# A change to a kernel

A Trainium2 kernel in Tile. Each change is traced through the code before it is run; then its result is given, and at the end why.

## The inputs

From the reference program:

~~~python
kernel_name = 'mk_decoder_preln_d2_seqx_r8_4de48b'
~~~

The reference program's inputs, by name, type and shape:

~~~text
x: float32 [64, 64, 256]
ctx_512: float32 [64, 64, 64]
L0_attn_norm_scale: float32 [256]
L0_attn_in_proj_w: float32 [256, 1284]
L0_attn_conv_weight: float32 [4, 512]
L0_attn_conv_bias: float32 [512]
L0_attn_A_log: float32 [4]
L0_attn_dt_bias: float32 [4]
L0_attn_D: float32 [512]
L0_attn_out_proj_w: float32 [512, 256]
L0_xattn_Wq: float32 [2048, 256]
L0_xattn_w_kc_q: float32 [16, 128, 192]
L0_xattn_w_kc_kv: float32 [16, 128, 64]
L0_xattn_W_qr: float32 [16, 192, 64]
L0_xattn_W_kr: float32 [16, 64, 64]
L0_xattn_Wo: float32 [256, 2048]
L0_ffn_Wr: float32 [256, 7]
L0_ffn_br: float32 [7]
L0_ffn_gate_bias: float32 [7]
L0_ffn_Wup: float32 [7, 256, 256]
L0_ffn_bup: float32 [7, 256]
L0_ffn_Wgate: float32 [7, 256, 256]
L0_ffn_bgate: float32 [7, 256]
L0_ffn_Wdown: float32 [7, 256, 256]
L0_ffn_bdown: float32 [7, 256]
L0_ffn_Wsu: float32 [256, 256]
L0_ffn_bsu: float32 [256]
L0_ffn_Wsg: float32 [256, 256]
L0_ffn_bsg: float32 [256]
L0_ffn_Wsd: float32 [256, 256]
L0_ffn_bsd: float32 [256]
L1_attn_time_decay: float32 [256]
L1_attn_time_first: float32 [256]
L1_attn_time_mix_key: float32 [1, 1, 256]
L1_attn_time_mix_value: float32 [1, 1, 256]
L1_attn_time_mix_receptance: float32 [1, 1, 256]
L1_attn_Wk: float32 [256, 256]
L1_attn_Wv: float32 [256, 256]
L1_attn_Wr: float32 [256, 256]
L1_attn_Wo: float32 [256, 256]
L1_ffn_gate_w: float32 [64, 256]
L1_ffn_mask_up_w: float32 [8, 256, 8]
L1_ffn_gate_proj_w: float32 [8, 176, 256]
L1_ffn_up_proj_w: float32 [8, 176, 256]
L1_ffn_down_proj_w: float32 [8, 256, 176]
L1_ffn_inv_map: int32 [8, 8]
~~~

## The kernel

This version passes the check below. Parts that the changes do not touch are left out, as marked.

~~~python
import concourse.bass as bass
import concourse.tile as tile
from concourse import mybir
F32 = mybir.dt.float32
I32 = mybir.dt.int32
AF = mybir.ActivationFunctionType
ALU = mybir.AluOpType
AX = mybir.AxisListType
PSUM = bass.MemoryType.PSUM
P = 128
D = 256
TB = 512
NT = TB // P
S = 64
NB = TB // S
NBLK = 8
STAGES = (0, 1, 2, 3, 4, 5)
# ... lines 18 to 20 left out
NEG = -1e38
def bc(ap, axis, n):
    ap = ap.unsqueeze(axis)
    shape = list(ap.shape)
    shape[axis] = n
    return ap.to_broadcast(shape)
class Net:
    def __init__(self, tc, io):
        self.tc, self.nc, self.io = tc, tc.nc, io
        self.wpools = {}
    def pool(self, name, side, bufs=1):
# ... lines 32 to 34 left out
    def setup(self):
        nc, io = self.nc, self.io
        self.cp = self.tc.alloc_tile_pool(name="const", bufs=1, side="left")
# ... lines 38 to 40 left out
        self.ident = self.cp.tile([P, P], F32, name="ident")
# ... lines 42 to 48 left out
    def mm(self, shape, name):
        return self.pp.tile(shape, F32, tag="mm", bufs=8 - 2 * self.n_big, name=name)
    def big(self, shape, name):
        return self.pp.tile(shape, F32, tag="big", bufs=self.n_big, name=name)
# ... lines 53 to 55 left out
    def stats(self, wk, blk):
        nc = self.nc
        st = wk.tile([P, NT, 6], F32, tag="ln_st", bufs=2, name="ln_st")
        mv = wk.tile([P, NT, 2], F32, tag="ln_mv", bufs=2, name="ln_mv")
# ... lines 60 to 64 left out
        rs = wk.tile([P, NT], F32, tag="ln_rs", bufs=2, name="ln_rs")
        nc.gpsimd.tensor_tensor(rs, ve, self.mhalf, ALU.pow)
        return mv, rs
    def neg_mean_times(self, wk, mv, rs, tag="ln_nm"):
        nm = wk.tile([P, NT], F32, tag=tag, bufs=2, name=tag)
# ... lines 70 to 76 left out
    def transposed(self, h):
        out = []
        for c in range(2):
            ps = self.mm([P, TB], "hT_ps")
# ... lines 81 to 84 left out
    def ln_T(self, wk, blk, eng):
        nc = self.nc
        mv, rs = self.stats(wk, blk)
        nm = self.neg_mean_times(wk, mv, rs)
        h = self.norm(wk, blk, rs, nm, eng)
        ps = self.transposed(h)
        hT = wk.tile([P, 2, TB], F32, tag="hT", bufs=2, name="hT")
        nc.scalar.copy(hT[:, 0], ps[0])
        nc.vector.tensor_copy(hT[:, 1], ps[1])
        return hT
    def add_to_x(self, n, ps):
        self.nc.vector.tensor_add(self.x[:, n], self.x[:, n], ps)
    def w_ssm(self, side):
        nc, io = self.nc, self.io
# ... lines 99 to 105 left out
        w["U"] = wp.tile([P, P], F32, name="ssm_U")
        self.load(w["U"], io["c_U"])
        w["L"] = wp.tile([P, P], F32, name="ssm_L")
# ... lines 109 to 117 left out
        for c in range(2):
            nc.vector.tensor_scalar(w["in"][:, c], w["in"][:, c], w["ns"][:, c:c + 1], None, ALU.mult)
        return w
    def softplus(self, wk, dt, raw):
# ... lines 122 to 126 left out
        nc.vector.scalar_tensor_tensor(ab, raw, -1.0, raw, ALU.mult, ALU.min)
        nc.scalar.activation(e, ab, AF.Exp)
        nc.vector.tensor_scalar(d, e, 2.0, None, ALU.add)
        nc.vector.reciprocal(d, d)
        nc.vector.tensor_mul(s, e, d)
        nc.vector.tensor_mul(z, s, s)
        nc.vector.tensor_scalar(p, z, 1.0 / 17, None, ALU.mult)
        for k in (15, 13, 11, 9, 7, 5, 3):
            nc.vector.scalar_tensor_tensor(p, p, 1.0 / k, z, ALU.add, ALU.mult)
# ... lines 136 to 142 stand in the diff
        r2 = wk.tile([P, NT], F32, tag="r2", bufs=2, name="r2")
        nc.vector.tensor_mul(r2, rs, rs)
        nc.vector.tensor_mul(r2, r2, mv[:, :, 1])
        nc.vector.tensor_scalar(r2, r2, RMS_EPS, None, ALU.add)
        rr = wk.tile([P, NT], F32, tag="rr", bufs=2, name="rr")
        nc.gpsimd.tensor_tensor(rr, r2, self.mhalf, ALU.pow)
        nc.vector.tensor_mul(rr, rr, rs)
        nr = self.neg_mean_times(wk, mv, rr, "ln_nr")
        h = self.norm(wk, blk, rr, nr, nc.gpsimd)
        r1 = wk.tile([P, NT], F32, tag="r1", bufs=2, name="r1")
        nc.vector.tensor_scalar(r1, rs, 1.0, None, ALU.add)
        ps = self.transposed(h)
        hT = wk.tile([P, 2, TB], F32, tag="hT", bufs=2, name="hT")
        nc.scalar.copy(hT[:, 0], ps[0])
        nc.vector.tensor_copy(hT[:, 1], ps[1])
        for t in range(NT):
            n = blk * NT + t
            nc.gpsimd.tensor_scalar(self.x[:, n], self.x[:, n], r1[:, t:t + 1], nm[:, t:t + 1], ALU.mult, ALU.add)
        def proj(col):
            ps = self.mm([P, TB], "proj")
            for c in range(2):
                te.matmul(ps, w["in"][:, c, col:col + P], hT[:, c], start=c == 0, stop=c == 1)
            return ps
        pdt = self.mm([P, NT, 4], "pdt")
        for t in range(NT):
            for c in range(2):
                te.matmul(pdt[:, t], hT[:, c, t * P:(t + 1) * P], w["in"][:, c, 1024:1028], start=c == 0, stop=c == 1)
        raw = wk.tile([P, NT, 4], F32, tag="raw", bufs=2, name="raw")
        nc.vector.tensor_add(raw, pdt, bc(w["dtb"], 1, NT))
        dt = wk.tile([P, NT, 4], F32, tag="dt", bufs=2, name="dt")
        self.softplus(wk, dt, raw)
        la = wk.tile([P, NT, 4], F32, tag="la", bufs=2, name="la")
        nc.vector.tensor_mul(la, dt, bc(w["A"], 1, NT))
        bT = wk.tile([P, TB], F32, tag="bT", bufs=2, name="bT")
# ... lines 177 to 185 stand in the diff
            nc.scalar.activation(acc, px, AF.Identity, bias=w["cb"][:, q:q + 1], scale=w["cw"][:, 3, q:q + 1])
            for k in (2, 1, 0):
                m = 3 - k
                nc.vector.scalar_tensor_tensor(acc[:, :, m:], px[:, :, :S - m], w["cw"][:, k, q:q + 1], acc[:, :, m:], ALU.mult, ALU.add)
            nc.scalar.activation(xs[:, q], acc.rearrange("p b s -> p (b s)"), AF.Silu)
# ... lines 191 to 224 stand in the diff
        w["q"] = wp.tile([P, 2, 16, S], F32, name="xa_q")
        w["vo"] = wp.tile([P, 8, D], F32, name="xa_vo")
        w["cos"] = wp.tile([P, S], F32, name="xa_cos")
        self.load(w["cos"], self.io["c_cos"])
        w["sin"] = wp.tile([P, S], F32, name="xa_sin")
        self.load(w["sin"], self.io["c_sin"])
        return w
    def prep_xattn(self, wk, w, g):
# ... lines 233 to 240 stand in the diff
        for c in range(2):
            self.load(kq[:, c], io["xa_kcqT"][c * 96:(c + 1) * 96, hs])
        qr = get("qr", [S, 4, 192])
        self.load(qr, io["xa_qrT"][:, hs])
        kr = get("kr", [S, 4, S])
        self.load(kr, io["xa_krT"][:, hs])
        kv = get("kv", [P, 4, S])
        self.load(kv, io["L0_xattn_w_kc_kv"].rearrange("h k d -> k h d")[:, hs])
        wo = get("wo", [P, 4, D])
        self.load(wo, io["xa_WoT"].rearrange("(h k) o -> k h o", k=P)[:, hs])
        py = self.mm([96, 2, 4, S], "xp_py")
        for j in range(4):
            for c in range(2):
                te.matmul(py[:, c, j], qr[:, j, c * 96:(c + 1) * 96], kr[:, j], start=True, stop=True)
        y = get("y", [96, 2, 4, S])
        nc.vector.tensor_copy(y, py)
        pz = self.mm([P, 4, S], "xp_pz")
        for j in range(4):
            for c in range(2):
                te.matmul(pz[:, j], kq[:, c, j], y[:, c, j], start=c == 0, stop=c == 1)
        z = get("z", [P, 4, S])
        nc.vector.tensor_copy(z, pz)
        pw = self.mm([P, 2, 4, S], "xp_pw")
        for j in range(4):
            for c in range(2):
                te.matmul(pw[:, c, j], wq[:, j, c * P:(c + 1) * P], z[:, j], start=True, stop=True)
        nc.vector.tensor_copy(w["q"][:, :, hs], pw)
        pv = self.mm([P, 2, D], "xp_pv")
        for j in range(4):
            te.matmul(pv[(j % 2) * S:(j % 2 + 1) * S, j // 2], kv[:, j], wo[:, j], start=True, stop=True)
        nc.vector.tensor_copy(w["vo"][:, 2 * g:2 * g + 2], pv)
    def xattn_kv(self, wk, w, blk):
        nc, te = self.nc, self.nc.tensor
        cv = self.io["ctx_512"].rearrange("b t d -> t b d")[:, blk * NB:(blk + 1) * NB]
        c2 = wk.tile([P, NB, S], F32, tag="c2", bufs=2, name="c2")
        for j in range(2):
            self.load(c2[j * S:(j + 1) * S], cv)
        a = wk.tile([P, NB, S], F32, tag="kva", bufs=1, name="kva")
        b = wk.tile([P, NB, S], F32, tag="kvb", bufs=1, name="kvb")
        nc.gpsimd.tensor_mul(a, c2, bc(w["cos"], 1, NB))
        hf = S // 2
        nc.gpsimd.tensor_mul(b[:, :, :hf], c2[:, :, hf:], bc(w["sin"][:, :hf], 1, NB))
        nc.gpsimd.tensor_mul(b[:, :, hf:], c2[:, :, :hf], bc(w["sin"][:, hf:], 1, NB))
        kv = wk.tile([P, NB, P], F32, tag="kv", bufs=2, name="kv")
        nc.gpsimd.memset(kv, 0.0)
        for j in range(2):
            r = slice(j * S, (j + 1) * S)
            nc.gpsimd.tensor_add(kv[r, :, r], a[r], b[r])
        ps = self.big([P, NB, P], "kvT_ps")
        for i in range(NB):
            te.transpose(ps[:, i], kv[:, i], self.ident)
# ... lines 292 to 338 stand in the diff
        w = dict(pool=wp)
        w["r"] = wp.tile([P, 2, 7], F32, name="moe_r")
        self.load(w["r"], io["L0_ffn_Wr"].rearrange("(c p) e -> p c e", p=P))
        for n, src in (("br", "L0_ffn_br"), ("gb", "L0_ffn_gate_bias"), ("rank", "c_rank")):
# ... lines 343 to 346 left out
        w["bu"], w["bg"] = vec[:, 0:16], vec[:, 16:32]
        w["bd"] = wp.tile([8, D], F32, name="moe_bd")
        self.load(w["bd"][0:7], io["L0_ffn_bdown"])
        self.load(w["bd"][7:8], io["L0_ffn_bsd"].unsqueeze(0))
        for n, a, b in (("u", "L0_ffn_Wup", "L0_ffn_Wsu"), ("g", "L0_ffn_Wgate", "L0_ffn_Wsg"), ("d", "L0_ffn_Wdown", "L0_ffn_Wsd")):
            w[n] = wp.tile([P, 8, 2, D], F32, name="moe_" + n)
# ... lines 353 to 356 left out
    def moe_route(self, wk, w, hT):
        nc, te, v = self.nc, self.nc.tensor, self.nc.vector
# ... lines 359 to 365 left out
        gate, bg, eq, oh, mask, s1 = t("gate"), t("bg"), t("eq"), t("oh"), t("mask"), t("s1", [P, NT])
        v.tensor_add(gate, pl[:, :, 0:7], bc(w["br"], 1, NT))
        v.tensor_add(bg, gate, bc(w["gb"], 1, NT))
        for k in range(2):
# ... lines 370 to 374 left out
            if k == 0:
                v.scalar_tensor_tensor(bg, mask, -3e38, bg, ALU.mult, ALU.add)
        v.tensor_add(mask, mask, oh)
        v.tensor_scalar(mask, mask, BIG, -BIG, ALU.mult, ALU.add)
        v.tensor_add(gate, gate, mask)
        v.tensor_reduce(s1, gate, AX.X, ALU.max)
        v.tensor_sub(gate, gate, bc(s1, 2, 7))
        nc.scalar.activation(gate, gate, AF.Exp)
        v.tensor_reduce(s1, gate, AX.X, ALU.add)
        v.reciprocal(s1, s1)
        pr = t("pr", [P, NT, 8])
        v.memset(pr[:, :, 7], 1.0)
        v.tensor_mul(pr[:, :, 0:7], gate, bc(s1, 2, 7))
        pt = self.mm([8, TB], "prT_ps")
        for i in range(NT):
            te.transpose(pt[:, i * P:(i + 1) * P], pr[:, i], self.ident)
# ... lines 391 to 427 stand in the diff
        w = dict(pool=wp)
        for n in "kvro":
            w[n] = wp.tile([P, 2, D], F32, name="wkv_" + n)
            self.load(w[n], io["L1_attn_W" + n].rearrange("(c p) n -> p c n", p=P))
# ... lines 432 to 434 left out
        nc.scalar.activation(w["td"], w["td"], AF.Exp)
        nc.vector.tensor_scalar(w["td"], w["td"], -1.0, None, ALU.mult)
        w["tdp"] = wp.tile([P, 2, NB, S + 1], F32, name="wkv_tdp")
        nc.vector.memset(w["tdp"], 0.0)
        for c in range(2):
# ... lines 440 to 468 stand in the diff
            return t
        def proj(n, t):
            ps = self.big([P, 2, TB], "p" + n)
            for m in range(2):
# ... lines 473 to 487 stand in the diff
        e1s, e2s, ev = padded("e1s", 0.0), padded("e2s", 0.0), padded("ev", 0.0)
        _, e1 = plain("e1")
        _, e2 = plain("e2")
        for c in range(2):
            q = slice(c * NB, (c + 1) * NB)
            td, tf = w["td"][:, c:c + 1], w["tf"][:, c:c + 1]
            v.scalar_tensor_tensor(e1s[:, q, 1:], mp[:, q], td, mc[:, q], ALU.add, ALU.subtract)
            v.scalar_tensor_tensor(e1[:, q], k[:, q], tf, mp[:, q], ALU.add, ALU.max)
            v.scalar_tensor_tensor(e2[:, q], k[:, q], tf, e1[:, q], ALU.add, ALU.subtract)
        gp.tensor_sub(e1, mp, e1)
        gp.tensor_sub(e2s[:, :, 1:], k, mc)
        for t in (e1s[:, :, 1:], e2s[:, :, 1:], e1, e2):
            nc.scalar.activation(t, t, AF.Exp)
        gp.tensor_mul(ev[:, :, 1:], e2s[:, :, 1:], vs)
        num = wk.tile([P, NQ, S + 1], F32, tag="wk_num", bufs=1, name="wk_num")
        den = wk.tile([P, NQ, S + 1], F32, tag="wk_den", bufs=1, name="wk_den")
        v.tensor_tensor_scan(flat(den), flat(e1s), flat(e2s), 0.0, ALU.mult, ALU.add)
        v.tensor_tensor_scan(flat(num), flat(e1s), flat(ev), 0.0, ALU.mult, ALU.add)
        _, dn = plain("dn")
        o, ov = plain("o", 2)
        v.tensor_mul(dn, e1, den[:, :, :S])
        v.tensor_add(dn, dn, e2)
        v.reciprocal(dn, dn)
        gp.tensor_mul(ov, e1, num[:, :, :S])
        gp.tensor_mul(e2, e2, vs)
# ... lines 513 to 522 stand in the diff
        wp = self.pool("w_gqa", side)
        w = dict(pool=wp)
# ... lines 525 to 543 stand in the diff
        self.load(c1, ctx.rearrange("b t d -> (b t) d").rearrange("(n p) d -> p n d", p=P)[:, blk * NT:(blk + 1) * NT])
# ... lines 545 to 551 stand in the diff
                gp.tensor_copy(vb[r, i, :, j, 0:8], c2[r, i].rearrange("p (q j d) -> p q j d", j=2, d=8)[:, :, j])
        pk = self.mm([S, TB], "pk")
        for t in range(NT):
            te.transpose(pk[:, t * P:(t + 1) * P], c1[:, t], self.ident)
        kT = wk.tile([S, TB], F32, tag="kT", bufs=2, name="kT")
# ... lines 557 to 605 stand in the diff
        w = dict(pool=wp)
        w["r"] = wp.tile([P, 2, S], F32, name="ffn_r")
        self.load(w["r"], io["ffn_rT"].rearrange("(c p) e -> p c e", p=P))
        w["gu"] = wp.tile([P, 8, 2, 352], F32, name="ffn_gu")
        w["d"] = wp.tile([88, 8, 2, D], F32, name="ffn_d")
        for g in range(8):
            self.load(w["gu"][:, g], io["ffn_guT"][g].rearrange("(c p) n -> p c n", p=P))
# ... lines 613 to 615 left out
        w["mgu"] = wp.tile([S, 8, 352], F32, name="ffn_mgu")
        idx = wp.tile([S, S], I32, name="ffn_idx")
        self.load(idx, io["L1_ffn_inv_map"].rearrange("g s -> (g s)").partition_broadcast(S))
        w["at"] = wp.tile([S, S], F32, name="ffn_at")
# ... lines 620 to 623 left out
        v.tensor_copy(w["at"], idx)
        v.tensor_scalar(neg, w["at"], 0.0, float(S), ALU.is_lt, ALU.mult)
        v.tensor_add(w["at"], w["at"], neg)
        v.tensor_scalar(w["at"], w["at"], 0.0, S - 1.0, ALU.max, ALU.min)
        v.tensor_scalar(w["at"], w["at"], row, None, ALU.is_equal)
        return w
    def prep_ffn(self, w):
        for g in range(8):
            ps = self.mm([S, 352], "mgu_ps")
            for c in range(2):
                self.nc.tensor.matmul(ps, w["mu"][:, g, c], w["gu"][:, g, c], start=c == 0, stop=c == 1)
            self.nc.vector.tensor_copy(w["mgu"][:, g], ps)
    def ffn_route(self, wk, w, hT):
        nc, te, v, gp = self.nc, self.nc.tensor, self.nc.vector, self.nc.gpsimd
        def t(n, s, bufs=2):
            return wk.tile(s, F32, tag="fr_" + n, bufs=bufs, name="fr_" + n)
        pl = self.mm([P, NT, S], "pl")
        for i in range(NT):
            for c in range(2):
                te.matmul(pl[:, i], hT[:, c, i * P:(i + 1) * P], w["r"][:, c], start=c == 0, stop=c == 1)
        s1, sc = t("s1", [P, NT]), t("sc", [P, NT, S])
        v.tensor_reduce(s1, pl, AX.X, ALU.max)
        v.tensor_sub(sc, pl, bc(s1, 2, S))
        nc.scalar.activation(sc, sc, AF.Exp)
        v.tensor_reduce(s1, sc, AX.X, ALU.add)
        v.reciprocal(s1, s1)
        v.tensor_mul(sc, sc, bc(s1, 2, S))
        m8, rest = t("m8", [P, NT, 8]), t("rest", [P, NT, S])
        for i in range(NT):
            v.max(m8[:, i], sc[:, i])
            v.match_replace(rest[:, i], m8[:, i], sc[:, i], 0.0)
        v.tensor_sub(sc, sc, rest)
        pt = self.mm([S, TB], "weT_ps")
        for i in range(NT):
            te.transpose(pt[:, i * P:(i + 1) * P], sc[:, i], self.ident)
        weT = t("weT", [S, TB])
        nc.scalar.copy(weT, pt)
        pf = self.mm([P, NT, S], "pf")
        for i in range(NT):
            te.matmul(pf[:, i], weT[:, i * P:(i + 1) * P], w["at"], start=True, stop=True)
        fl, z = t("fl", [P, NT * 8, 8]), t("z", [P, NT * 8, 8])
        v.tensor_copy(fl.rearrange("p (n g) s -> p n (g s)", g=8), pf)
        sca, mx = t("sca", [P, NT * 8]), t("mx", [P, NT * 8])
        v.tensor_reduce(sca, fl, AX.X, ALU.add)
        v.tensor_scalar(z, fl, 0.0, -1e9, ALU.is_equal, ALU.mult)
        v.tensor_add(fl, fl, z)
        v.tensor_reduce(mx, fl, AX.X, ALU.max)
        v.tensor_sub(fl, fl, bc(mx, 2, 8))
        nc.scalar.activation(fl, fl, AF.Exp)
        v.tensor_reduce(mx, fl, AX.X, ALU.add)
        v.reciprocal(mx, mx)
        v.tensor_mul(fl, fl, bc(mx, 2, 8))
        pm = self.mm([S, TB], "smT_ps")
        for i in range(NT):
            te.transpose(pm[:, i * P:(i + 1) * P], fl[:, i * 8:(i + 1) * 8].rearrange("p g s -> p (g s)"), self.ident)
# ... lines 679 to 716 stand in the diff
        for p in range(6):
            if p < 5:
# ... lines 719 to 733 stand in the diff
        self.cp.release()
def host_layout(inputs):
    import numpy as np
    a = {k: np.ascontiguousarray(np.asarray(v)) for k, v in inputs.items()}
# ... lines 738 to 743 left out
    def cols(*vs):
        return np.ascontiguousarray(np.concatenate([v.reshape(-1, P) for v in vs]).T)
# ... lines 746 to 761 left out
    same = (i[:, None] // S) == (i[None] // S)
# ... lines 763 to 781 left out
    arrays, io = {}, {}
    for name, a in host_layout(inputs).items():
        arrays[f"in_{name}_dram"] = a
        io[name] = nc.dram_tensor(f"in_{name}_dram", a.shape, mybir.dt.from_np(a.dtype), kind="ExternalInput").ap()
# ... lines 786 to 790 left out
~~~

## The check

Each version is built for the chip and then run in the instruction-level simulator with its race detector on. The run must end, and the outputs must be finite and agree with the reference within bounds. A version can fail by a data race, a semaphore race, a deadlock, NaN or inf, wrong values, a read of memory that it has not written, or a refusal by the build. The simulator fills memory that was never written with NaN and refuses most reads of bytes that still belong to an earlier tile. Tile gives a tile its slot at its first write; tiles of one tag take their slots in the order in which the code first writes them, while other ready work may be reordered; a deadlock over slots is found when the kernel is built.

## Change 1, to the kernel above

~~~diff
--- before.py
+++ after.py
@@ -136,7 +136,7 @@
         nc.vector.scalar_tensor_tensor(p, p, 1.0, s, ALU.add, ALU.mult)
         nc.vector.tensor_scalar(d, raw, 0.0, None, ALU.max)
         nc.vector.scalar_tensor_tensor(dt, p, 2.0, d, ALU.mult, ALU.add)
-    def ssm_block(self, wk, w, blk):
+    def ssm_front(self, wk, w, blk):
         nc, te = self.nc, self.nc.tensor
         mv, rs = self.stats(wk, blk)
         nm = self.neg_mean_times(wk, mv, rs)
@@ -177,9 +177,9 @@
         cT = wk.tile([P, TB], F32, tag="cT", bufs=2, name="cT")
         nc.scalar.copy(bT, proj(1028))
         nc.vector.tensor_copy(cT, proj(1156))
-        sg = wk.tile([P, 4, TB], F32, tag="sg", bufs=1, name="sg")
+        sg = wk.tile([P, 4, TB], F32, tag="sg", bufs=2, name="sg")
         xs = wk.tile([P, 4, TB], F32, tag="xs", bufs=2, name="xs")
-        g2 = wk.tile([P, 4, TB], F32, tag="g2", bufs=1, name="g2")
+        g2 = wk.tile([P, 4, TB], F32, tag="g2", bufs=2, name="g2")
         for q in range(4):
             px = proj(512 + q * P).rearrange("p (b s) -> p b s", s=S)
             acc = wk.tile([P, NB, S], F32, tag="acc", bufs=2, name="acc")
@@ -191,34 +191,40 @@
         for q in range(4):
             nc.scalar.activation(sg[:, q], proj(q * P), AF.Silu)
             nc.vector.scalar_tensor_tensor(g2[:, q], xs[:, q], w["D"][:, q:q + 1], sg[:, q], ALU.mult, ALU.mult)
-        for t in range(NT):
-            tok = slice(t * P, (t + 1) * P)
-            pcb = self.mm([P, P], "pcb")
-            te.matmul(pcb, bT[:, tok], cT[:, tok], start=True, stop=True)
-            cbm = wk.tile([P, P], F32, tag="cbm", bufs=2, name="cbm")
-            nc.vector.tensor_mul(cbm, pcb, w["U"])
-            ul = wk.tile([P, 4, P], F32, tag="ul", bufs=2, name="ul")
-            nc.gpsimd.tensor_mul(ul, bc(w["U"], 1, 4), bc(la[:, t], 2, P))
-            pld = self.mm([P, 4, P], "pld")
-            te.matmul(pld, w["L"], ul, start=True, stop=True)
-            m = wk.tile([P, 4, P], F32, tag="m", bufs=2, name="m")
-            nc.scalar.activation(m, pld, AF.Exp)
-            nc.gpsimd.tensor_mul(m, m, bc(cbm, 1, 4))
-            pxt = self.mm([P, 4, P], "pxt")
-            for q in range(4):
-                te.transpose(pxt[:, q], xs[:, q, tok], self.ident)
-            xdt = wk.tile([P, 4, P], F32, tag="xdt", bufs=2, name="xdt")
-            nc.vector.tensor_mul(xdt, pxt, bc(dt[:, t], 2, P))
-            py = self.mm([P, 4, P], "py")
-            for q in range(4):
-                te.matmul(py[:, q], xdt[:, q], m[:, q], start=True, stop=True)
-            y = wk.tile([P, 4, P], F32, tag="y", bufs=2, name="y")
-            nc.vector.tensor_mul(y, py, sg[:, :, tok])
-            nc.gpsimd.tensor_add(y, y, g2[:, :, tok])
-            po = self.mm([P, D], "po")
-            for q in range(4):
-                te.matmul(po, y[:, q], w["out"][:, q], start=q == 0, stop=q == 3)
-            self.add_to_x(blk * NT + t, po)
+        return dict(la=la, dt=dt, bT=bT, cT=cT, sg=sg, xs=xs, g2=g2)
+    def ssm_mix(self, wk, w, f, blk, t, st):
+        nc, te = self.nc, self.nc.tensor
+        tok = slice(t * P, (t + 1) * P)
+        pcb = self.mm([P, P], "pcb")
+        te.matmul(pcb, f["bT"][:, tok], f["cT"][:, tok], start=True, stop=True)
+        cbm = wk.tile([P, P], F32, tag="cbm", bufs=2, name="cbm")
+        nc.vector.tensor_mul(cbm, pcb, w["U"])
+        ul = wk.tile([P, 4, P], F32, tag="ul", bufs=2, name="ul")
+        nc.gpsimd.tensor_mul(ul, bc(w["U"], 1, 4), bc(f["la"][:, t], 2, P))
+        pld = self.mm([P, 4, P], "pld")
+        te.matmul(pld, w["L"], ul, start=True, stop=True)
+        m = st["m"] = wk.tile([P, 4, P], F32, tag="m", bufs=2, name="m")
+        nc.scalar.activation(m, pld, AF.Exp)
+        nc.gpsimd.tensor_mul(m, m, bc(cbm, 1, 4))
+        pxt = self.mm([P, 4, P], "pxt")
+        for q in range(4):
+            te.transpose(pxt[:, q], f["xs"][:, q, tok], self.ident)
+        xdt = st["xdt"] = wk.tile([P, 4, P], F32, tag="xdt", bufs=2, name="xdt")
+        nc.vector.tensor_mul(xdt, pxt, bc(f["dt"][:, t], 2, P))
+    def ssm_scan(self, wk, w, f, blk, t, st):
+        nc, te = self.nc, self.nc.tensor
+        tok = slice(t * P, (t + 1) * P)
+        py = self.mm([P, 4, P], "py")
+        for q in range(4):
+            te.matmul(py[:, q], st["xdt"][:, q], st["m"][:, q], start=True, stop=True)
+        y = st["y"] = wk.tile([P, 4, P], F32, tag="y", bufs=2, name="y")
+        nc.vector.tensor_mul(y, py, f["sg"][:, :, tok])
+        nc.gpsimd.tensor_add(y, y, f["g2"][:, :, tok])
+    def ssm_out(self, wk, w, f, blk, t, st):
+        po = self.mm([P, D], "po")
+        for q in range(4):
+            self.nc.tensor.matmul(po, st["y"][:, q], w["out"][:, q], start=q == 0, stop=q == 3)
+        self.add_to_x(blk * NT + t, po)
     def w_xattn(self, side):
         wp = self.pool("w_xattn", side)
         w = dict(pool=wp)
@@ -233,8 +239,7 @@
         nc, te, io = self.nc, self.nc.tensor, self.io
         hs = slice(4 * g, 4 * g + 4)
         def get(name, shape):
-            t = wk.tile(shape, F32, tag="xp_" + name, bufs=2, name="xp_" + name)
-            return t
+            return wk.tile(shape, F32, tag="xp_" + name, bufs=1, name="xp_" + name)
         wq = get("wq", [P, 4, D])
         self.load(wq, io["L0_xattn_Wq"].rearrange("(h k) c -> k h c", k=P)[:, hs])
         kq = get("kq", [96, 2, 4, P])
@@ -292,47 +297,53 @@
         kvT = wk.tile([P, NB, P], F32, tag="kvT", bufs=2, name="kvT")
         nc.scalar.copy(kvT, ps)
         return kv, kvT
-    def xattn_block(self, wk, w, blk):
+    def xattn_front(self, wk, w, blk):
         nc, te = self.nc, self.nc.tensor
         kv, kvT = self.xattn_kv(wk, w, blk)
         hT = self.ln_T(wk, blk, nc.vector)
         wq = w["q"].rearrange("p c h d -> p c (h d)")
-        qT = wk.tile([P, 8, TB], F32, tag="qT", bufs=1, name="qT")
+        qT = wk.tile([P, 8, TB], F32, tag="qT", bufs=2, name="qT")
         for hp in range(8):
             ps = self.mm([P, TB], "q_ps")
             for c in range(2):
                 te.matmul(ps, wq[:, c, hp * P:(hp + 1) * P], hT[:, c], start=c == 0, stop=c == 1)
             (nc.scalar.copy if hp % 2 else nc.vector.tensor_copy)(qT[:, hp], ps)
-        for t in range(NT):
-            sc = self.big([P, 16, S], "sc")
-            for hp in range(8):
-                for j in range(2):
-                    i = 2 * t + j
-                    te.matmul(sc[j * S:(j + 1) * S, 2 * hp:2 * hp + 2], qT[:, hp, i * S:(i + 1) * S], kvT[:, i], start=True, stop=True)
-            mx = wk.tile([P, 16], F32, tag="mx", bufs=2, name="mx")
-            nc.vector.tensor_reduce(mx, sc, AX.X, ALU.max)
-            p = wk.tile([P, 16, S], F32, tag="p", bufs=2, name="p")
-            nc.vector.tensor_sub(p, sc, bc(mx, 2, S))
-            nc.scalar.activation(p, p, AF.Exp)
-            sm = wk.tile([P, 16], F32, tag="sm", bufs=2, name="sm")
-            nc.vector.tensor_reduce(sm, p, AX.X, ALU.add)
-            nc.vector.reciprocal(sm, sm)
-            nc.gpsimd.tensor_mul(p, p, bc(sm, 2, S))
-            pt = self.big([P, 8, P], "pt")
-            for hp in range(8):
-                te.transpose(pt[:, hp], p[:, 2 * hp:2 * hp + 2].rearrange("p h t -> p (h t)"), self.ident)
-            pT = wk.tile([P, 8, P], F32, tag="pT", bufs=2, name="pT")
-            nc.scalar.copy(pT, pt)
-            cT = wk.tile([P, 8, P], F32, tag="ctxT", bufs=2, name="ctxT")
+        return dict(kv=kv, kvT=kvT, qT=qT)
+    def xattn_scores(self, wk, w, f, blk, t, st):
+        nc, te = self.nc, self.nc.tensor
+        sc = self.big([P, 16, S], "sc")
+        for hp in range(8):
             for j in range(2):
-                r = slice(j * S, (j + 1) * S)
-                pc = self.mm([P, 8, S], "pc")
-                te.matmul(pc, kv[:, 2 * t + j], pT[:, :, r], start=True, stop=True)
-                (nc.scalar.copy if j else nc.vector.tensor_copy)(cT[:, :, r], pc)
-            po = self.mm([P, D], "po")
-            for hp in range(8):
-                te.matmul(po, cT[:, hp], w["vo"][:, hp], start=hp == 0, stop=hp == 7)
-            self.add_to_x(blk * NT + t, po)
+                i = 2 * t + j
+                te.matmul(sc[j * S:(j + 1) * S, 2 * hp:2 * hp + 2], f["qT"][:, hp, i * S:(i + 1) * S], f["kvT"][:, i], start=True, stop=True)
+        mx = wk.tile([P, 16], F32, tag="mx", bufs=2, name="mx")
+        nc.vector.tensor_reduce(mx, sc, AX.X, ALU.max)
+        p = st["p"] = wk.tile([P, 16, S], F32, tag="p", bufs=2, name="p")
+        nc.vector.tensor_sub(p, sc, bc(mx, 2, S))
+        nc.scalar.activation(p, p, AF.Exp)
+        sm = wk.tile([P, 16], F32, tag="sm", bufs=2, name="sm")
+        nc.vector.tensor_reduce(sm, p, AX.X, ALU.add)
+        nc.vector.reciprocal(sm, sm)
+        nc.gpsimd.tensor_mul(p, p, bc(sm, 2, S))
+    def xattn_turn(self, wk, w, f, blk, t, st):
+        pt = self.big([P, 8, P], "pt")
+        for hp in range(8):
+            self.nc.tensor.transpose(pt[:, hp], st["p"][:, 2 * hp:2 * hp + 2].rearrange("p h t -> p (h t)"), self.ident)
+        pT = st["pT"] = wk.tile([P, 8, P], F32, tag="pT", bufs=2, name="pT")
+        self.nc.scalar.copy(pT, pt)
+    def xattn_values(self, wk, w, f, blk, t, st):
+        nc, te = self.nc, self.nc.tensor
+        cT = st["cT"] = wk.tile([P, 8, P], F32, tag="ctxT", bufs=2, name="ctxT")
+        for j in range(2):
+            r = slice(j * S, (j + 1) * S)
+            pc = self.mm([P, 8, S], "pc")
+            te.matmul(pc, f["kv"][:, 2 * t + j], st["pT"][:, :, r], start=True, stop=True)
+            (nc.scalar.copy if j else nc.vector.tensor_copy)(cT[:, :, r], pc)
+    def xattn_out(self, wk, w, f, blk, t, st):
+        po = self.mm([P, D], "po")
+        for hp in range(8):
+            self.nc.tensor.matmul(po, st["cT"][:, hp], w["vo"][:, hp], start=hp == 0, stop=hp == 7)
+        self.add_to_x(blk * NT + t, po)
     def w_moe(self, side):
         wp = self.pool("w_moe", side)
         io = self.io
@@ -391,37 +402,43 @@
         prT = t("prT", [8, TB])
         v.tensor_copy(prT, pt)
         return pr, prT
-    def moe_block(self, wk, w, blk):
-        nc, te = self.nc, self.nc.tensor
-        hT = self.ln_T(wk, blk, nc.gpsimd)
+    def moe_front(self, wk, w, blk):
+        hT = self.ln_T(wk, blk, self.nc.gpsimd)
         pr, prT = self.moe_route(wk, w, hT)
-        for e in range(8):
-            uT = wk.tile([P, 2, TB], F32, tag="uT", bufs=2, name="uT")
-            for m in range(2):
-                ps = self.mm([P, TB], "u_ps")
-                for c in range(2):
-                    te.matmul(ps, w["u"][:, e, c, m * P:(m + 1) * P], hT[:, c], start=c == 0, stop=c == 1)
-                k = 2 * e + m
-                nc.scalar.activation(uT[:, m], ps, AF.Identity, bias=w["bu"][:, k:k + 1])
-            gT = wk.tile([P, 2, TB], F32, tag="gT", bufs=2, name="gT")
-            for m in range(2):
-                ps = self.mm([P, TB], "g_ps")
-                for c in range(2):
-                    te.matmul(ps, w["g"][:, e, c, m * P:(m + 1) * P], uT[:, c], start=c == 0, stop=c == 1)
-                k = 2 * e + m
-                nc.scalar.activation(gT[:, m], ps, AF.Silu, bias=w["bg"][:, k:k + 1])
-                nc.gpsimd.tensor_mul(gT[:, m], gT[:, m], uT[:, m])
-            for t in range(NT):
-                n = blk * NT + t
-                tok = slice(t * P, (t + 1) * P)
-                ps = self.mm([P, D], "d_ps")
-                for c in range(2):
-                    te.matmul(ps, gT[:, c, tok], w["d"][:, e, c], start=c == 0, stop=c == 1 and e < 7)
-                if e < 7:
-                    nc.vector.scalar_tensor_tensor(self.x[:, n], ps, pr[:, t, e:e + 1], self.x[:, n], ALU.mult, ALU.add)
-                else:
-                    te.matmul(ps, prT[:, tok], w["bd"], start=False, stop=True)
-                    self.add_to_x(n, ps)
+        return dict(hT=hT, pr=pr, prT=prT)
+    def moe_up(self, wk, w, f, blk, e, st):
+        nc, te = self.nc, self.nc.tensor
+        uT = st["uT"] = wk.tile([P, 2, TB], F32, tag="uT", bufs=2, name="uT")
+        for m in range(2):
+            ps = self.mm([P, TB], "u_ps")
+            for c in range(2):
+                te.matmul(ps, w["u"][:, e, c, m * P:(m + 1) * P], f["hT"][:, c], start=c == 0, stop=c == 1)
+            k = 2 * e + m
+            nc.scalar.activation(uT[:, m], ps, AF.Identity, bias=w["bu"][:, k:k + 1])
+    def moe_gate(self, wk, w, f, blk, e, st):
+        nc, te = self.nc, self.nc.tensor
+        uT = st["uT"]
+        gT = st["gT"] = wk.tile([P, 2, TB], F32, tag="gT", bufs=2, name="gT")
+        for m in range(2):
+            ps = self.mm([P, TB], "g_ps")
+            for c in range(2):
+                te.matmul(ps, w["g"][:, e, c, m * P:(m + 1) * P], uT[:, c], start=c == 0, stop=c == 1)
+            k = 2 * e + m
+            nc.scalar.activation(gT[:, m], ps, AF.Silu, bias=w["bg"][:, k:k + 1])
+            nc.gpsimd.tensor_mul(gT[:, m], gT[:, m], uT[:, m])
+    def moe_down(self, wk, w, f, blk, e, st):
+        nc, te = self.nc, self.nc.tensor
+        for t in range(NT):
+            n = blk * NT + t
+            tok = slice(t * P, (t + 1) * P)
+            ps = self.mm([P, D], "d_ps")
+            for c in range(2):
+                te.matmul(ps, st["gT"][:, c, tok], w["d"][:, e, c], start=c == 0, stop=c == 1 and e < 7)
+            if e < 7:
+                nc.vector.scalar_tensor_tensor(self.x[:, n], ps, f["pr"][:, t, e:e + 1], self.x[:, n], ALU.mult, ALU.add)
+            else:
+                te.matmul(ps, f["prT"][:, tok], w["bd"], start=False, stop=True)
+                self.add_to_x(n, ps)
     def w_wkv(self, side):
         nc, io = self.nc, self.io
         wp = self.pool("w_wkv", side)
@@ -440,29 +457,28 @@
             nc.vector.tensor_scalar(w["tdp"][:, c], w["tdp"][:, c], w["td"][:, c:c + 1], None, ALU.add)
         nc.vector.memset(w["tdp"][:, :, :, 0:1], NEG)
         return w
-    def wkv_block(self, wk, w, blk):
+    def wkv_padded(self, wk, n, fill, bufs=1):
+        t = wk.tile([P, 2, NB, S + 1], F32, tag="wk_" + n, bufs=bufs, name="wk_" + n)
+        t = t.rearrange("p c b s -> p (c b) s")
+        self.nc.gpsimd.memset(t[:, :, 0:1], fill)
+        return t
+    def wkv_plain(self, wk, n, bufs=1):
+        t = wk.tile([P, 2, TB], F32, tag="wk_" + n, bufs=bufs, name="wk_" + n)
+        return t, t.rearrange("p c (b s) -> p (c b) s", s=S)
+    def wkv_front(self, wk, w, blk):
         nc, te, v, gp = self.nc, self.nc.tensor, self.nc.vector, self.nc.gpsimd
         mv, rs = self.stats(wk, blk)
         nm = self.neg_mean_times(wk, mv, rs)
         h = self.norm(wk, blk, rs, nm, gp)
         ps = self.transposed(h)
-        NQ = 2 * NB
-        def padded(n, fill, bufs=1):
-            t = wk.tile([P, 2, NB, S + 1], F32, tag="wk_" + n, bufs=bufs, name="wk_" + n)
-            t = t.rearrange("p c b s -> p (c b) s")
-            gp.memset(t[:, :, 0:1], fill)
-            return t
-        def plain(n, bufs=1):
-            t = wk.tile([P, 2, TB], F32, tag="wk_" + n, bufs=bufs, name="wk_" + n)
-            return t, t.rearrange("p c (b s) -> p (c b) s", s=S)
-        hp = padded("hp", 0.0, 2)
+        hp = self.wkv_padded(wk, "hp", 0.0, 2)
         cur, prv = hp[:, :, 1:], hp[:, :, :S]
         for c in range(2):
             nc.scalar.copy(cur[:, c * NB:(c + 1) * NB], ps[c].rearrange("p (b s) -> p b s", s=S))
-        _, d = plain("d")
+        _, d = self.wkv_plain(wk, "d")
         gp.tensor_sub(d, cur, prv)
         def mixed(j):
-            t, tv = plain("mix", 2)
+            t, tv = self.wkv_plain(wk, "mix", 2)
             for c in range(2):
                 q = slice(c * NB, (c + 1) * NB)
                 v.scalar_tensor_tensor(tv[:, q], d[:, q], w["m"][:, j, c:c + 1], prv[:, q], ALU.mult, ALU.add)
@@ -473,15 +489,24 @@
                 for c in range(2):
                     te.matmul(ps[:, m], w[n][:, c, m * P:(m + 1) * P], t[:, c], start=c == 0, stop=c == 1)
             return ps, ps.rearrange("p c (b s) -> p (c b) s", s=S)
+        kp = self.wkv_padded(wk, "k", NEG, 2)
+        nc.scalar.copy(kp[:, :, 1:], proj("k", mixed(0))[1])
+        _, vs = self.wkv_plain(wk, "v", 2)
+        nc.scalar.copy(vs, proj("v", mixed(1))[1])
+        r, rv = self.wkv_plain(wk, "r", 2)
+        nc.scalar.activation(r, proj("r", mixed(2))[0], AF.Sigmoid)
+        return dict(kp=kp, vs=vs, rv=rv)
+    def wkv_scan(self, wk, w, f, blk, i, st):
+        nc, v, gp = self.nc, self.nc.vector, self.nc.gpsimd
+        NQ = 2 * NB
+        kp, vs, rv = f["kp"], f["vs"], f["rv"]
+        k = kp[:, :, 1:]
+        def padded(n, fill):
+            return self.wkv_padded(wk, n, fill)
+        def plain(n, bufs=1):
+            return self.wkv_plain(wk, n, bufs)
         def flat(t):
             return t.rearrange("p q s -> p (q s)")
-        kp = padded("k", NEG)
-        k = kp[:, :, 1:]
-        nc.scalar.copy(k, proj("k", mixed(0))[1])
-        _, vs = plain("v")
-        nc.scalar.copy(vs, proj("v", mixed(1))[1])
-        r, rv = plain("r")
-        nc.scalar.activation(r, proj("r", mixed(2))[0], AF.Sigmoid)
         mx = wk.tile([P, NQ, S + 1], F32, tag="wk_mx", bufs=1, name="wk_mx")
         v.tensor_tensor_scan(flat(mx), w["tdp"].rearrange("p c b s -> p (c b s)"), flat(kp), NEG, ALU.add, ALU.max)
         mc, mp = mx[:, :, 1:], mx[:, :, :S]
@@ -513,10 +538,12 @@
         gp.tensor_add(ov, ov, e2)
         gp.tensor_mul(rv, rv, dn)
         gp.tensor_mul(ov, ov, rv)
+        st["o"] = o
+    def wkv_out(self, wk, w, f, blk, i, st):
         for t in range(NT):
             po = self.mm([P, D], "po")
             for c in range(2):
-                te.matmul(po, o[:, c, t * P:(t + 1) * P], w["o"][:, c], start=c == 0, stop=c == 1)
+                self.nc.tensor.matmul(po, st["o"][:, c, t * P:(t + 1) * P], w["o"][:, c], start=c == 0, stop=c == 1)
             self.add_to_x(blk * NT + t, po)
     def w_gqa(self, side):
         nc, io = self.nc, self.io
@@ -525,19 +552,19 @@
         w["mask"] = wp.tile([S, 8], F32, name="gqa_mask")
         self.load(w["mask"], io["c_kvmask"])
         w["k"] = []
-        for i in range(4):
+        for i in range(10):
             t = wp.tile([72, 8, S], F32, name=f"gqa_k{i}")
             self.load(t[S:72], io["c_kvrows"])
             w["k"].append(t)
         w["v"] = []
-        for i in range(2):
+        for i in range(3):
             t = wp.tile([P, NB, 4, 2, 9], F32, name=f"gqa_v{i}")
             nc.gpsimd.memset(t, 0.0)
             for j in range(2):
                 nc.gpsimd.memset(t[j * S:(j + 1) * S, :, :, j, 8:9], 1.0)
             w["v"].append(t)
         return w
-    def gqa_block(self, wk, w, blk):
+    def gqa_front(self, wk, w, blk):
         nc, te, v, gp = self.nc, self.nc.tensor, self.nc.vector, self.nc.gpsimd
         ctx = self.io["ctx_512"]
         c1 = wk.tile([P, NT, S], F32, tag="c1", bufs=2, name="c1")
@@ -545,7 +572,7 @@
         c2 = wk.tile([P, NB, S], F32, tag="c2", bufs=2, name="c2")
         for j in range(2):
             self.load(c2[j * S:(j + 1) * S], ctx.rearrange("b t d -> t b d")[:, blk * NB:(blk + 1) * NB])
-        vb = w["v"][blk % 2]
+        vb = w["v"][blk % len(w["v"])]
         for j in range(2):
             r = slice(j * S, (j + 1) * S)
             for i in range(NB):
@@ -557,49 +584,60 @@
         nc.scalar.copy(kT, pk)
         mv, rs = self.stats(wk, blk)
         nm = self.neg_mean_times(wk, mv, rs)
-        for t in range(NT):
-            n = blk * NT + t
-            kb = []
+        return dict(vb=vb, kT=kT, rs=rs, nm=nm)
+    def gqa_queries(self, wk, w, f, blk, t, st):
+        nc, te, gp = self.nc, self.nc.tensor, self.nc.gpsimd
+        rs, nm = f["rs"], f["nm"]
+        n = blk * NT + t
+        kb = st["kb"] = []
+        for j in range(2):
+            kt = w["k"][(2 * n + j) % len(w["k"])]
+            i = 2 * t + j
+            gp.tensor_mul(kt[0:S], bc(f["kT"][:, i * S:(i + 1) * S], 1, 8), bc(w["mask"], 2, S))
+            kb.append(kt.rearrange("p k t -> p (k t)"))
+        qa = st["qa"] = wk.tile([P, 4, 72], F32, tag="qa", bufs=4, name="qa")
+        xg = self.x[:, n].rearrange("p (k g d) -> p g k d", k=8, g=4)
+        for g in range(4):
+            gp.tensor_scalar(qa[:, g, 0:S].rearrange("p (k d) -> p k d", d=8), xg[:, g], rs[:, t:t + 1], nm[:, t:t + 1], ALU.mult, ALU.add)
+        pq = self.mm([S, 4, P], "pq")
+        for g in range(4):
+            te.transpose(pq[:, g], qa[:, g, 0:S], self.ident)
+        qT = st["qT"] = wk.tile([S, 4, P], F32, tag="qT", bufs=2, name="qT")
+        nc.scalar.copy(qT, pq)
+    def gqa_max(self, wk, w, f, blk, t, st):
+        for g in range(4):
+            sc = self.mm([P, 8, S], "sc")
             for j in range(2):
-                kt = w["k"][(2 * n + j) % 4]
-                i = 2 * t + j
-                gp.tensor_mul(kt[0:S], bc(kT[:, i * S:(i + 1) * S], 1, 8), bc(w["mask"], 2, S))
-                kb.append(kt.rearrange("p k t -> p (k t)"))
-            qa = wk.tile([P, 4, 72], F32, tag="qa", bufs=2, name="qa")
-            xg = self.x[:, n].rearrange("p (k g d) -> p g k d", k=8, g=4)
-            for g in range(4):
-                gp.tensor_scalar(qa[:, g, 0:S].rearrange("p (k d) -> p k d", d=8), xg[:, g], rs[:, t:t + 1], nm[:, t:t + 1], ALU.mult, ALU.add)
-            pq = self.mm([S, 4, P], "pq")
-            for g in range(4):
-                te.transpose(pq[:, g], qa[:, g, 0:S], self.ident)
-            qT = wk.tile([S, 4, P], F32, tag="qT", bufs=2, name="qT")
-            nc.scalar.copy(qT, pq)
-            for g in range(4):
-                sc = self.mm([P, 8, S], "sc")
-                for j in range(2):
-                    te.matmul(sc[j * S:(j + 1) * S], qT[:, g, j * S:(j + 1) * S], kb[j][0:S], start=True, stop=True)
-                v.tensor_reduce(qa[:, g, S:72], sc, AX.X, ALU.max, negate=True)
-            pq2 = self.mm([72, 4, P], "pq2")
-            for g in range(4):
-                te.transpose(pq2[:, g], qa[:, g], self.ident)
-            qT2 = wk.tile([72, 4, P], F32, tag="qT2", bufs=2, name="qT2")
-            v.tensor_copy(qT2, pq2)
-            po = self.mm([P, 4, 8, 9], "po")
-            for j in range(2):
-                r = slice(j * S, (j + 1) * S)
-                st = self.big([P, 4, 4, S], "st")
-                for kp in range(4):
-                    te.matmul(st[:, kp], kb[j][:, kp * P:(kp + 1) * P], qT2[:, :, r], start=True, stop=True)
-                pT = wk.tile([P, 4, 4, S], F32, tag="pT", bufs=2, name="pT")
-                nc.scalar.activation(pT, st, AF.Exp, scale=8.0 ** -0.5)
-                for kp in range(4):
-                    for g in range(4):
-                        te.matmul(po[r, g, 2 * kp:2 * kp + 2], pT[:, kp, g], vb[:, 2 * t + j, kp], start=True, stop=True)
-            rc = wk.tile([P, 4, 8], F32, tag="rc", bufs=2, name="rc")
-            v.reciprocal(rc, po[:, :, :, 8])
-            at = wk.tile([P, D], F32, tag="at", bufs=2, name="at")
-            v.tensor_mul(at.rearrange("p (k g d) -> p g k d", k=8, g=4), po[:, :, :, 0:8], bc(rc, 3, 8))
-            gp.tensor_add(self.x[:, n], self.x[:, n], at)
+                self.nc.tensor.matmul(sc[j * S:(j + 1) * S], st["qT"][:, g, j * S:(j + 1) * S], st["kb"][j][0:S], start=True, stop=True)
+            self.nc.vector.tensor_reduce(st["qa"][:, g, S:72], sc, AX.X, ALU.max, negate=True)
+    def gqa_turn(self, wk, w, f, blk, t, st):
+        pq = self.mm([72, 4, P], "pq2")
+        for g in range(4):
+            self.nc.tensor.transpose(pq[:, g], st["qa"][:, g], self.ident)
+        qT = st["qT2"] = wk.tile([72, 4, P], F32, tag="qT2", bufs=2, name="qT2")
+        self.nc.vector.tensor_copy(qT, pq)
+    def gqa_weights(self, wk, w, f, blk, t, st):
+        st["pT"] = []
+        for j in range(2):
+            ps = self.big([P, 4, 4, S], "st")
+            for kp in range(4):
+                self.nc.tensor.matmul(ps[:, kp], st["kb"][j][:, kp * P:(kp + 1) * P], st["qT2"][:, :, j * S:(j + 1) * S], start=True, stop=True)
+            pT = wk.tile([P, 4, 4, S], F32, tag="pT", bufs=4, name="pT")
+            self.nc.scalar.activation(pT, ps, AF.Exp, scale=8.0 ** -0.5)
+            st["pT"].append(pT)
+    def gqa_values(self, wk, w, f, blk, t, st):
+        te, v = self.nc.tensor, self.nc.vector
+        n = blk * NT + t
+        po = self.mm([P, 4, 8, 9], "po")
+        for j in range(2):
+            for kp in range(4):
+                for g in range(4):
+                    te.matmul(po[j * S:(j + 1) * S, g, 2 * kp:2 * kp + 2], st["pT"][j][:, kp, g], f["vb"][:, 2 * t + j, kp], start=True, stop=True)
+        rc = wk.tile([P, 4, 8], F32, tag="rc", bufs=2, name="rc")
+        v.reciprocal(rc, po[:, :, :, 8])
+        at = wk.tile([P, D], F32, tag="at", bufs=2, name="at")
+        v.tensor_mul(at.rearrange("p (k g d) -> p g k d", k=8, g=4), po[:, :, :, 0:8], bc(rc, 3, 8))
+        self.nc.gpsimd.tensor_add(self.x[:, n], self.x[:, n], at)
     def w_ffn(self, side):
         nc, te, io = self.nc, self.nc.tensor, self.io
         wp = self.pool("w_ffn", side)
@@ -679,38 +717,70 @@
         smT = t("smT", [S, TB])
         nc.scalar.copy(smT, pm)
         return sca, smT
-    def ffn_block(self, wk, w, blk):
+    def ffn_front(self, wk, w, blk):
+        hT = self.ln_T(wk, blk, self.nc.gpsimd)
+        sca, smT = self.ffn_route(wk, w, hT)
+        return dict(hT=hT, sca=sca, smT=smT, acc={})
+    def ffn_up(self, wk, w, f, blk, i, st):
         nc, te, v = self.nc, self.nc.tensor, self.nc.vector
-        hT = self.ln_T(wk, blk, nc.gpsimd)
-        sca, smT = self.ffn_route(wk, w, hT)
-        for t in range(NT):
-            n = blk * NT + t
-            tok = slice(t * P, (t + 1) * P)
-            acc = self.mm([P, D], "acc")
-            for g in range(0, 8, 2):
-                a = wk.tile([P, 2, 176], F32, tag="a", bufs=3, name="a")
-                for j in range(2):
-                    pg = self.mm([P, 352], "gu_ps")
-                    for c in range(2):
-                        te.matmul(pg, hT[:, c, tok], w["gu"][:, g + j, c], start=c == 0, stop=False)
-                    te.matmul(pg, smT[:, tok], w["mgu"][:, g + j], start=False, stop=True)
-                    k = t * 8 + g + j
-                    nc.scalar.activation(a[:, j], pg[:, 0:176], AF.Silu)
-                    v.scalar_tensor_tensor(a[:, j], a[:, j], sca[:, k:k + 1], pg[:, 176:352], ALU.mult, ALU.mult)
-                pa = self.mm([88, 2, 2, P], "aT_ps")
-                for j in range(2):
-                    for c in range(2):
-                        te.transpose(pa[:, j, c], a[:, j, c * 88:(c + 1) * 88], self.ident)
-                aT = wk.tile([88, 2, 2, P], F32, tag="aT", bufs=3, name="aT")
-                (nc.scalar.copy if g % 4 else v.tensor_copy)(aT, pa)
-                for j in range(2):
-                    for c in range(2):
-                        te.matmul(acc, aT[:, j, c], w["d"][:, g + j, c], start=g + j + c == 0, stop=g + j + c == 8)
-            self.add_to_x(n, acc)
+        t, g = divmod(i, 4)
+        tok = slice(t * P, (t + 1) * P)
+        a = st["a"] = wk.tile([P, 2, 176], F32, tag="a", bufs=3, name="a")
+        for j in range(2):
+            e = 2 * g + j
+            pg = self.mm([P, 352], "gu_ps")
+            for c in range(2):
+                te.matmul(pg, f["hT"][:, c, tok], w["gu"][:, e, c], start=c == 0, stop=False)
+            te.matmul(pg, f["smT"][:, tok], w["mgu"][:, e], start=False, stop=True)
+            nc.scalar.activation(a[:, j], pg[:, 0:176], AF.Silu)
+            v.scalar_tensor_tensor(a[:, j], a[:, j], f["sca"][:, t * 8 + e:t * 8 + e + 1], pg[:, 176:352], ALU.mult, ALU.mult)
+    def ffn_turn(self, wk, w, f, blk, i, st):
+        pa = self.mm([88, 2, 2, P], "aT_ps")
+        for j in range(2):
+            for c in range(2):
+                self.nc.tensor.transpose(pa[:, j, c], st["a"][:, j, c * 88:(c + 1) * 88], self.ident)
+        aT = st["aT"] = wk.tile([88, 2, 2, P], F32, tag="aT", bufs=3, name="aT")
+        (self.nc.scalar.copy if i % 2 else self.nc.vector.tensor_copy)(aT, pa)
+    def ffn_down(self, wk, w, f, blk, i, st):
+        t, g = divmod(i, 4)
+        n = blk * NT + t
+        if g == 0:
+            f["acc"][t] = self.mm([P, D], "acc")
+        for j in range(2):
+            for c in range(2):
+                self.nc.tensor.matmul(f["acc"][t], st["aT"][:, j, c], w["d"][:, 2 * g + j, c], start=g + j + c == 0, stop=g + j + c == 5)
+        if g == 3:
+            self.add_to_x(n, f["acc"][t])
+            self.nc.sync.dma_start(self.ov[:, n], self.x[:, n])
+    def phase(self, p, wk, w, front, n_items, ahead, stages, extra=None):
+        fs = {0: front(wk, w, 0)}
+        states = [{} for _ in range(NBLK * n_items)]
+        for k in range(NBLK * n_items + len(stages) - 1):
+            b, i = divmod(k, n_items)
+            if i == ahead and b + 1 < NBLK:
+                fs[b + 1] = front(wk, w, b + 1)
+            for d, stage in enumerate(stages):
+                if 0 <= k - d < len(states):
+                    b, i = divmod(k - d, n_items)
+                    stage(wk, w, fs[b], b, i, states[k - d])
+            if extra:
+                extra(wk, k)
     def run(self):
         self.setup()
+        self.ov = self.io["out"].rearrange("b s d -> (b s) d").rearrange("(n p) d -> p n d", p=P)
         loads = [self.w_ssm, self.w_xattn, self.w_moe, self.w_wkv, self.w_gqa, self.w_ffn]
-        blocks = [self.ssm_block, self.xattn_block, self.moe_block, self.wkv_block, self.gqa_block, self.ffn_block]
+        phases = [
+            (self.ssm_front, NT, 1, [self.ssm_mix, self.ssm_scan, self.ssm_out]),
+            (self.xattn_front, NT, 1, [self.xattn_scores, self.xattn_turn, self.xattn_values, self.xattn_out]),
+            (self.moe_front, 8, 4, [self.moe_up, self.moe_gate, self.moe_down]),
+            (self.wkv_front, 1, 0, [self.wkv_scan, self.wkv_out]),
+            (self.gqa_front, NT, 1, [self.gqa_queries, self.gqa_max, self.gqa_turn, self.gqa_weights, self.gqa_values]),
+            (self.ffn_front, 4 * NT, 8, [self.ffn_up, self.ffn_turn, self.ffn_down]),
+        ]
+        extras = {
+            0: lambda wk, k: k % NT == 2 and k < 4 * NT and self.prep_xattn(wk, w[1], k // NT),
+            4: lambda wk, k: k == 0 and self.prep_ffn(w[5]),
+        }
         side = ("left", "right")
         w = {0: loads[0](side[0])}
         self.load_rest_of_x()
@@ -719,15 +789,13 @@
                 w[p + 1] = loads[p + 1](side[(p + 1) % 2])
             self.open_psum((0, 2, 0, 2, 2, 0)[p])
             wk = self.pool(f"work{p}", side[p % 2])
-            for b in range(NBLK):
-                if p in STAGES:
-                    blocks[p](wk, w[p], b)
-                if p == 0 and b < 4:
-                    self.prep_xattn(wk, w[1], b)
-                if p == 4 and b == 0:
-                    self.prep_ffn(w[5])
+            if p in STAGES:
+                self.phase(p, wk, w[p], *phases[p], extras.get(p))
+            else:
+                for k in range(4 * NT):
+                    p in extras and extras[p](wk, k)
                 if p == 5:
-                    self.nc.sync.dma_start(self.io["out"].rearrange("b s d -> (b s) d").rearrange("(n p) d -> p n d", p=P)[:, b * NT:(b + 1) * NT], self.x[:, b * NT:(b + 1) * NT])
+                    self.nc.sync.dma_start(self.ov, self.x)
             wk.release()
             w[p]["pool"].release()
             self.pp.release()
~~~

### Trace

1. Hunks in order.
- `ssm_block` becomes `ssm_front`, `ssm_mix`, `ssm_scan`, `ssm_out`; tags `sg` and `g2` go from 1 to 2 slots.
- `prep_xattn`: tags `xp_*` go from 2 slots to 1.
- `xattn_block` becomes a front and four stages; `qT` goes to 2 slots, `kv` and `kvT` keep 2.
- `moe_block` becomes a front and three stages.
- `wkv_block` becomes `wkv_front`, `wkv_scan`, `wkv_out`; `wk_k`, `wk_v`, `wk_r` go to 2 slots.
- `w_gqa`: 10 key tiles, 3 value tiles. `gqa_block` becomes a front and five stages; `qa` and `pT` have 4 slots.
- `ffn_block` becomes three stages, with `acc` kept in `f["acc"]` and output DMAs per `n`.
- `phase` and `run`: a software pipeline with prefetched fronts and `extras`.

2. `phase` by hand with `n_items` = 4, `ahead` = 1, three stages. k=0: mix(0). k=1: front(1), mix(1), scan(0). k=2: mix(2), scan(1), out(0). k=5: front(2), mix(5), scan(4), out(3). k=31: mix(31), scan(30), out(29). k=33: only out(31), since `k - d < len(states)` drops the rest, and `b + 1 < NBLK` stops a ninth front. Every `fs[b]` exists before item 4b. For wkv, `n_items` is 1 and `ahead` 0: k=0 makes front(1) then scan(0); k=8 runs out(7) alone. All 8 blocks are covered.

3. SSM slots. Front(2) at k=5 takes the `sg`, `g2`, `xs`, `bT`, `cT`, `la`, `dt` slots of block 0. Their last readers are mix(3) at k=3 and scan(3) at k=4; out(3) at k=5 reads only `st["y"]`. `m` and `xdt` live from mix to the next step's scan, `y` from scan to out: two slots each suffice. The front changes x of block b+1 by `gpsimd.tensor_scalar` before any `add_to_x` on that block, so the residual keeps its order.

4. `prep_xattn` runs at k=2, 6, 10, 14, which gives g=0..3 through `k // NT`. Each `xp_` tag occurs once per call, so the next call's load only waits for readers already traced. `w[1]` is loaded before `self.phase` in phase 0. All four `hs` ranges of `w["q"]` are filled before phase 1.

5. xattn. Stages are scores(k), turn(k-1), values(k-2), out(k-3). Does front(2) at k=5 collide? It takes the slot of kv(0), while values(3), in the same step but later in code, still reads `f["kv"][:, 2 * t + j]` of block 0. So `nc.gpsimd.memset(kv, 0.0)` for block 2 must wait for matmuls traced after it. Does that close a cycle?

6. Follow what values(3) needs. Its `pT` comes from turn(3) at k=4, whose `pt` precedes kvT_ps(2) in the order of tag `big`. Its `ctxT` slot is that of item 1, freed by out(1) at k=4. Its `pc` tiles follow, in tag `mm`, the two `hT_ps` and eight `q_ps` of front(2). Those depend on x, `hT` and `qT`; qT(0) had its last reader in scores(3) at k=3. None of them reads kv(2) or kvT(2).

7. The `big` tiles held back by kv(2) are kvT_ps(2), then sc(5) and pt(4); values(3) uses none of these. Hence the chain is kv(2) after values(3) after the `q_ps` tiles, without a return edge. Slots are given at first write and other ready work may pass, so the wait is satisfiable. The same holds for b=6, front(7) at k=25 against values(23). The old tile is released only after all its accessors, so its bytes are not taken early.

8. Other xattn tags: `kvT` and `qT` are read only by scores, so two slots do. `p`, `pT`, `ctxT` each pass to the next step. PSUM: two `big` of 4096 bytes are 4 banks, and `mm` has 8-4=4.

9. MoE. Front(b+1) comes at k=8b+4; block b-1 was finished by moe_down at k=8b+1. Live then are `hT`, `pr`, `prT` of b and b+1. `hT` has two slots. The slot count of `pr` and `prT` is set by `t` in lines left out (359 to 365), so it is not decided here; with one slot, `prT_ps` would stand ahead of needed `u_ps` tiles and stall. `uT` goes up to gate, `gT` gate to down, each within two slots. The bias matmul still closes the e=7 group in its own bank.

10. WKV. Front(b+1) precedes scan(b); `wk_k`, `wk_v`, `wk_r` of b-1 were consumed by scan(b-1). The single-slot `e1s`, `num`, `den` stay inside scan. `o` has two slots: scan(k) writes, out(k-1) reads. `wkv_padded` rewrites column 0 on each call, so no scan input is unwritten.

11. GQA key tiles: item n uses (2n)%10 and (2n+1)%10. At k=5 queries(5) writes tiles 0 and 1; their last reader, weights(0), ran at k=3. Rows 64:72 are loaded for all ten. Values: front(3) at k=9 writes `w["v"][0]`, block 0's, whose item 3 was read at k=7. Block 1's tile is separate while values(5) reads it at k=9. Of the stages, only queries reads `rs`, `nm`, `kT`, so two slots hold.

12. `qa` lives from queries(k) to turn at k+2, three of four slots. `pT` takes two per item with values one step later, four in all. Queries reads x[:, n] and the front takes its statistics before values(n) adds, so normalisation sees the old x. In `po` every region is one start/stop matmul, so cleared bits cost nothing. `prep_ffn` at k=0 uses `w[5]`, already loaded.

13. FFN. `divmod(i, 4)` gives g=0..3; start holds only at 0+0+0, stop only at 3+1+1=5. Expert index 2g+j spans 0..7. `acc` stays open over four steps while `gu_ps` and `aT_ps` use the other seven `mm` slots. At k=8 front(1) comes while acc of t=1 is open; its route tiles are transient. Other `start=True` writes land in other banks, and the PSUM page of the Trainium skill limits the clear to the written bank. `fr_` tags have two slots for `sca` and `smT`.

14. Output: after `add_to_x(n, ...)`, `dma_start(self.ov[:, n], self.x[:, n])` reads the tracked x; each n is written once and regions are disjoint. All 32 are sent.

15. Space. Phase 0 gains 16384 bytes and loses 20480. Phase 1 gains 16384; visible tiles sum to about 199,000 bytes, allowing two slots for the unseen `h`, against about 212,800. Phase 3 is near 175,000, phase 4 near 160,000.

16. Weighing: no printed line shows a cycle, an unwritten read or an overrun. The riskiest access is values(3) reading kv(0) behind front(2); it closes because `q_ps` needs only `hT` and `w["q"]`, so `pc` can go first. The left-out MoE slot count remains a small doubt. The forecast is a pass.

Verdict before the run: it passes the check (chance of passing: 83 in 100).

### Result

The version passed the check.

## Why change 1 passed

A near version deadlocked:

~~~text
DeadlockException: Deadlock detected!
Tile c2_10683 (needed by I-10684, InstDMACopy from kernel.py::34) is waiting for a slot of tag 'c2' (without tag= or offset=, a tile's tag is its name) of pool 'work4' (bufs=2); all of that tag's slots are held by c2_10283, c2_9883.
Tile qa_9306 (needed by I-9307, InstTensorScalarPtr from kernel.py::601) is waiting for a slot of tag 'qa' (without tag= or offset=, a tile's tag is its name) of pool 'work4' (bufs=2); all of that tag's slots are held by qa_9186, qa_9276.
[cut]
~~~

From that version to this one:

~~~diff
--- before.py
+++ after.py
@@ -596,5 +596,5 @@
             gp.tensor_mul(kt[0:S], bc(f["kT"][:, i * S:(i + 1) * S], 1, 8), bc(w["mask"], 2, S))
             kb.append(kt.rearrange("p k t -> p (k t)"))
-        qa = st["qa"] = wk.tile([P, 4, 72], F32, tag="qa", bufs=2, name="qa")
+        qa = st["qa"] = wk.tile([P, 4, 72], F32, tag="qa", bufs=4, name="qa")
         xg = self.x[:, n].rearrange("p (k g d) -> p g k d", k=8, g=4)
         for g in range(4):
~~~

The easiest place to break is `qa` in the GQA pipeline. `phase` runs a step as queries(k), max(k-1), turn(k-2), so when queries(k) first writes its `qa`, those of items k-1 and k-2 are both still needed. Three are live; `bufs=4` leaves one spare.

With `bufs=2`, `qa` of item k needs the slot of item k-2, which turn(k-2) frees by reading `st["qa"][:, g]`. That transpose writes `pq2`, a tile of tag `mm`. Tiles of one tag are first written in code order, so `pq2` stands behind `pq` of item k, which transposes `qa` of item k and cannot start. The cycle closes.

The near run reports this: `qa_9306`, needed by I-9307 (an InstTensorScalarPtr, the `gp.tensor_scalar` into `qa`), waits while `qa_9186` and `qa_9276` hold all slots. The `c2_10683` wait is likely a consequence further along; the message is cut and does not say. The only differing line is the `qa` slot count.

The slot and order rules come from the check's description, the live count from the code. The old `gqa_block` finished each item's `pq2` before the next item's `qa`, so its two slots sufficed.

On a chip. No chip run of this version is shown, and a pass in the simulator leaves that open.

The trace in hindsight. The forecast was right. Step 12 decided it: `qa` "three of four slots" recounts correctly, though it does not say that two would deadlock through `pq2` in tag `mm`. Step 16 named another access as riskiest, values(3) behind front(2); its argument stands, since `pc` needs only `mm` slots that `hT_ps` and `q_ps` can free. Step 9 left the slot count of `pr` and `prT` open because its lines are left out; the build's success settles that no deadlock arises there. Step 15's phase totals, partly over unseen tiles, were estimates; the build settles that the pools fit.

To carry over. When a block is split into pipeline stages that run newest item first, count each tile from its first write to its last reader's step, including the item whose reader comes later in the same step. With fewer slots than that, check whether the freeing stage needs a shared-tag tile queued behind the blocked write.
